# A change to a kernel

A Trainium2 kernel in Tile. Each change is traced through the code before it is run; then its result is given, and at the end why.

## The inputs

From the reference program:

~~~python
kernel_name = 'mk_adj_preln_d4_adj_64_1405c8'
~~~

The reference program's inputs, by name, type and shape:

~~~text
x: float32 [8, 2048, 64]
adj: float32 [2048, 2048]
L0_gnn_embedding: float32 [2048, 16]
L0_gnn_weight: float32 [16, 3, 64, 64]
L0_gnn_bias: float32 [16, 64]
L1_gnn_intervention_value: float32 [1, 64]
L1_gnn_W1: float32 [64, 128]
L1_gnn_b1: float32 [64]
L1_gnn_W2: float32 [64, 64]
L1_gnn_b2: float32 [64]
L2_gnn_w_nl: float32 [64, 2]
L2_gnn_b_nl: float32 [64]
L2_gnn_w_out: float32 [64, 64]
L2_gnn_b_out: float32 [64]
L3_gnn_a: float32 [128, 1]
~~~

## The kernel

This version passes the check below. Parts that the changes do not touch are left out, as marked.

~~~python
from contextlib import ExitStack, nullcontext
import concourse.bass as bass
import concourse.tile as tile
from concourse import mybir
from concourse.masks import make_identity
from concourse._compat import with_exitstack
F32 = mybir.dt.float32
F32R = mybir.dt.float32r
BF16 = mybir.dt.bfloat16
I32 = mybir.dt.int32
U8 = mybir.dt.uint8
U16 = mybir.dt.uint16
# ... lines 13 to 20 left out
def kernel_body(tc: tile.TileContext, *args):
    nc = tc.nc
    with tc.tile_pool(name="flagp", bufs=1) as flagp:
# ... lines 24 to 31 left out
        self._nc, self.on = tc.nc, ()
# ... lines 33 to 51 left out
def uniform_path(
# ... lines 53 to 68 left out
    b_out: bass.AP,
    a: bass.AP,
    out: bass.AP,
):
    nc = InOrder(tc)
    P = 128
    B, N, C = x.shape
    NP = B // 2
    NCH = N // P
    NB = N // 512
    D, K = weight.shape[0], weight.shape[1]
    DG = 512 // C
    G2 = 2 * NCH
    dram = ctx.enter_context(tc.tile_pool(name="dram", bufs=1, space=bass.MemoryType.DRAM))
    pro, prx = ExitStack(), ExitStack()
    psums = [pro.enter_context(tc.tile_pool(name="psump", bufs=1, space=bass.MemoryType.PSUM))]
    consts = ctx.enter_context(tc.tile_pool(name="consts", bufs=1))
    adjp = ctx.enter_context(tc.tile_pool(name="adjp", bufs=1))
    small = ctx.enter_context(tc.tile_pool(name="small", bufs=2))
# ... lines 88 to 94 stand in the diff
        return BT[:, m] if m < KEEP else BTs[m - KEEP]
    def btf(m):
        return BT.bitcast(F32)[:, m] if m < KEEP else BTs[m - KEEP].bitcast(F32)
    xs = [dram.tile([P, NCH, 2 * C], F32, name=f"xs{p}") for p in range(NP)]
    hs = [dram.tile([P, NCH, 2 * C], F32, name=f"hs{p}") for p in range(NP)]
    crowD = dram.tile([1, N], F32, name="crowD")
# ... lines 101 to 108 stand in the diff
    ] for layer in range(2)]
    def bank(tag, name):
        return psums[-1].tile([P, 512], F32, tag=tag, name=name)
    def keep_warm(tag, times):
        warm = bank(tag, "warm")
        for _ in range(times):
            nc.tensor.matmul(warm[:, :P], ones, ones, start=True, stop=True)
    def block(tag, name, bufs):
        return work.tile([P, 4, 2 * C], F32, tag=tag, name=name, bufs=bufs)
    ident = consts.tile([P, P], F32, name="ident")
    nc.gpsimd.memset(ident, 0.0)
    order = [nc.gpsimd.affine_select(
        out=ident, in_=ident, compare_op=ALU.not_equal, fill=1.0, base=0,
        pattern=[[-1, P]], channel_multiplier=1,
# ... lines 123 to 128 stand in the diff
        return slice(4 * nb, 4 * nb + 4)
    def rows_of(a, m):
        return a.rearrange("(b p t) n -> b t p n", p=P, t=4)[m // 4, m % 4]
# ... lines 132 to 137 left out
    def load_x(layer, p, nb, queue=nc.sync):
        acc = block("acc", f"acc_{layer}_{p}_{nb}", 2)
        fill_x(acc, layer, p, nb, queue)
        return acc
    def fill_x(acc, layer, p, nb, queue=nc.sync):
        if layer == 0:
            return queue.dma_start(runs(acc), runs_of(x, p, nb))
        return queue.dma_start(acc, xs[p][:, part(nb), :])
    def load_h(p, nb, name, pool):
        t = pool.tile([P, 4, 2 * C], F32, tag="hb", name=f"hb_{name}", bufs=hbufs[-1])
        nc.sync.dma_start(t, hs[p][:, part(nb), :])
        return t
# ... lines 150 to 162 left out
    def load_planes(layer, p, nb, pool):
        t = pool.tile([P, 512], F32, tag="hb", name=f"pt_{layer}_{p}_{nb}", bufs=hbufs[-1])
        pt = bits(t).rearrange("f (s n) -> f s n", s=2)
# ... lines 166 to 178 left out
    def load_crow(nb, name, tag="crow"):
        t = work.tile([P, 512], F32, tag=tag, name=f"crow_{name}", bufs=2)
        nc.sync.dma_start(t, crowD[:, nb * 512:(nb + 1) * 512].to_broadcast([P, 512]))
        return t
# ... lines 183 to 188 left out
    pending, later = [], []
    powers, firsts, variances, scales = [], [], [], []
    squares, lows, stored, products = [], [], [], []
    ahead = []
    def norm_stages(xt, name, done, out_):
        z = block("z", f"z_{name}", 3)
        g = groups(z)
        mean = small.tile([P, 8], F32, name="mean")
        nc.vector.tensor_reduce(each(mean), nodes(xt), axis=AX.X, op=ALU.add)
        for e in range(2):
            firsts.append(nc.vector.scalar_tensor_tensor(
                split(z)[:, :, e], each(mean)[:, :, e, None].to_broadcast([P, 4, C]), -1.0 / C,
                nodes(xt)[:, :, e], op0=ALU.mult, op1=ALU.add
            ))
        sq = block("sq", f"sq_{name}", 1)
        squares.append(nc.scalar.activation(sq, z, AF.Square))
        yield
        var = small.tile([P, 8], F32, name="var", bufs=3)
        nc.vector.tensor_reduce(var, groups(sq), axis=AX.X, op=ALU.add)
        variances.append(
            nc.vector.tensor_scalar(var, var, 1.0 / C, EPS, op0=ALU.mult, op1=ALU.add)
        )
        rstd = small.tile([P, 8], F32, name="rstd", bufs=3)
        powers.append(nc.gpsimd.tensor_tensor(rstd, var, mhalf, op=ALU.pow))
        yield
        h = z if out_ is None else out_
        scales.append(nc.vector.scalar_tensor_tensor(
            groups(h), g, 0.0, rstd[:, :, None].to_broadcast([P, 8, C]), op0=ALU.max, op1=ALU.mult
        ))
        done(h)
        yield
    def norm_relu(xt, name, done, out_=None):
        n = norm_stages(xt, name, done, out_)
        next(n)
        pending.append([n, 2])
    def go_on():
        with tc.issue_after(ahead.pop().ins) if ahead else nullcontext():
            for e in list(pending):
                next(e[0])
                e[1] -= 1
                if e[1] == 0:
                    pending.remove(e)
        if lastp:
            split_next()
        ahead.clear()
        if later:
            later.pop(0)()
    def all_done():
        while pending:
            go_on()
    copies, joined = [], []
    lastp = []
    hbufs = [2]
    def halves(src, name, pool=None, later=None):
        pool, bufs = (mids[-1], 6) if pool is None else (pool, 4)
        Hq = pool.tile([P, 4, 2 * C], F32R, tag="H", name=f"H_{name}", bufs=bufs)
        Lq = pool.tile([P, 4, 2 * C], F32R, tag="L", name=f"L_{name}", bufs=bufs)
        Hv, Lv = (split(a) if len(src.shape) == 4 else a for a in (Hq, Lq))
        copies.append(nc.scalar.copy(Hv, src))
        def rest():
            lows.append(nc.vector.tensor_tensor(Lv, src, Hv.bitcast(F32), op=ALU.subtract))
        rest() if later is None else later.append(rest)
        return Hq, Lq
    def scaled(ps, out, crow):
        crow, to = (a.rearrange("p (t q) -> p t q", t=4) for a in (crow, out))
# ... lines 254 to 258 left out
    def product(hl, nb, name, out, crow, fill={}, tag="mm"):
        ps = bank(tag, f"bv_{name}")
        chunks(ps, hl, nb, range(NCH), fill)
        return scaled(ps, out, crow)
    def chunks(ps, hl, nb, ms, fill={}):
        for m in ms:
            for i in range(2):
                nc.tensor.matmul(
                    ps, hl[m // 4][i][:, m % 4, :], bt(m)[:, nb * 512:(nb + 1) * 512],
                    start=(m == 0 and i == 0), stop=(m == NCH - 1 and i == 1),
                )
            if m in fill:
                fill[m]()
    def transposed(src, name):
        pt = psums[-1].tile([P, 4, P], F32, tag="tr", name=f"pt_{name}")
        for t in range(4):
            nc.tensor.transpose(pt[:, t, :], src(t), ident)
        return pt
    def to_feat(h, out, name):
        pt = transposed(lambda t: h[:, t, :], name)
        nc.scalar.copy(out, pt.rearrange("p t n -> p (t n)"))
# ... lines 280 to 282 left out
    def term(k, name):
        if k == 1:
            return l0t.tile([P, 512], F32, tag="t1", name=name, bufs=4)
        return l0f.tile([P, 512], F32, tag="tf", name=name, bufs=3)
    def t_rows(k, p, nb):
# ... lines 288 to 303 stand in the diff
    prox = prx.enter_context(tc.tile_pool(name="prox", bufs=1))
    emb = consts.tile([P, NCH, D], F32, name="emb")
    norm_order = tuple((p, nb) for nb in range(NB) for p in range(2))
    x01, x0s, loads = [], [], []
    def load_x01(queue):
        p, nb = norm_order[len(x01)]
        nm = f"x_{p}_{nb}"
        if p == 1:
            t = term(1, nm).rearrange("p (j f) -> p j f", j=4)
        else:
            t = block("acc" if nb < 2 else "crow", nm, 2)
# ... lines 315 to 318 left out
    cols = consts.tile([P, NCH, 1], F32, name="cols")
# ... lines 320 to 342 left out
    def sign(m):
        def half(hf):
            part_ = slice(hf * (N // 2), (hf + 1) * (N // 2))
            signs.append(nc.scalar.activation(bt(m)[:, part_], btf(m)[:, part_], AF.Sign))
        for hf in range(2):
            behind_a(lambda: half(hf), signs)
    crows = []
    def make_crow(nb):
        pg = transposed(lambda t: cols[:, 4 * nb + t, :].to_broadcast([P, P]), f"c_{nb}")
        tag = "crow" if nb < 2 else "acc"
        crow = work.tile([P, 512], F32, tag=tag, name=f"crow_{nb}", bufs=2)
# ... lines 354 to 399 left out
    def back(src, p, nb):
        pt = transposed(lambda t: src[:, t * P:(t + 1) * P], f"t1_{p}_{nb}")
        return halves(pt, f"t1_{p}_{nb}")
# ... lines 403 to 412 left out
    def stage(k, i):
        p, nb = norm_order[k]
# ... lines 415 to 422 left out
        if i == 1:
            behind_v(lambda: next(norms[k]))
        else:
            behind_a(lambda: behind_v(lambda: next(norms[k])), (squares, None, copies)[i])
# ... lines 427 to 434 left out
    def step(p, m, banks):
        for i in range(2):
            for nb, ps in enumerate(banks):
                last = nc.tensor.matmul(
                    ps, hls[p][m // 4][i][:, m % 4, :], bt(m)[:, nb * 512:(nb + 1) * 512],
                    start=(m == 0 and i == 0), stop=(m == NCH - 1 and i == 1),
# ... lines 441 to 447 stand in the diff
    pool_loads(order[0], (
        (row, 0), (row, 1), (xb, 2), (row, 2), (row, 3), (xb, 3), (row, 4),
# ... lines 450 to 455 left out
    behind_a(lambda: signs.append(nc.scalar.activation(
        bt(0)[:, :N // 2], btf(0)[:, :N // 2], AF.Sign
    )), signs)
    stage(0, 2)
    behind_v(lambda: signs.append(nc.vector.tensor_scalar(
        bt(0)[:, N // 2:], btf(0)[:, N // 2:], 0.0, None, op0=ALU.is_gt
# ... lines 462 to 508 left out
    t1T, hl1 = [], []
    for nb in range(NB):
# ... lines 511 to 518 left out
    for nb in range(3):
        to_TD(banks[1][nb], nb)
    nm = "0_1_3a"
    tx = work.tile([P, 512], F32, tag="z", name=f"t1T_{nm}", bufs=3)
    ps = bank("b1", f"bv_{nm}")
    for m in range(NCH):
        if m in (2, 7, 12):
            go_back(1 + m // 5)
        for i in range(2):
            nc.tensor.matmul(
                ps, hls[1][m // 4][i][:, m % 4, :], bt(m)[:, 3 * 512:],
                start=(m == 0 and i == 0), stop=(m == NCH - 1 and i == 1),
            )
    scaled(ps, tx, crows[3])
    store_t(1, 1, 3, tx)
    ahead.clear()
# ... lines 535 to 537 left out
    psums.append(tip.enter_context(tc.tile_pool(
        name="psumt", bufs=2, space=bass.MemoryType.PSUM, reuse_waits="tile"
    )))
# ... lines 541 to 547 stand in the diff
            t.rearrange("p (b c) -> p b c", b=2),
            bass.AP(tensor=src.tensor, offset=src.offset, ap=[[0, P], [0, 2], [1, C]]),
        )
    def col(src, width, name, t=None):
        t = consts.tile([P, width], F32, name=name) if t is None else t
        for hf in range(2):
            nc.sync.dma_start(t[hf * C:(hf + 1) * C, :], src)
        return t
    b2r = consts.tile([P, C], F32, name="b2r")
    nc.sync.dma_start(b2r, b2[None, :].to_broadcast([P, C]))
    b1c = consts.tile([P, 1], F32, name="b1c")
    b1s = consts.tile([P, 1], F32, name="b1s")
    def make_weights():
        col(b1[:, None], 1, "b1c", b1c)
        b2c = col(b2[:, None], 1, "b2c")
# ... lines 563 to 576 stand in the diff
        ps = psums[-1].tile([P, 4, P], F32, tag="tr", name="wP")
        b2b, bnb = b2c.to_broadcast([P, P]), bnl.to_broadcast([P, P])
# ... lines 579 to 594 stand in the diff
    w1e = consts.tile([P, P], F32, name="w1e")
    ivt = consts.tile([P, 1], F32, name="ivt")
    def feat(i, name):
        if i == 0:
            return term(1, name)
        return lastp[0].tile([P, 512], F32, tag="fm", name=name, bufs=4)
    two = (slice(0, C), slice(C, P))
    mapped = []
    def back_two(fTs, wmat, name):
        ps = psums[-1].tile([P, 2, 512], F32, tag="big", name=f"bn_{name}")
        for i, fT in enumerate(fTs):
            for t in range(4):
                for hf in range(2):
                    for bb in range(2):
                        at = t * P + hf * C
                        mapped.append(nc.tensor.matmul(
                            ps[two[hf], bb, (4 * i + t) * C:(4 * i + t + 1) * C],
                            fT[two[bb], at:at + C], wmat[two[bb], two[bb]],
# ... lines 613 to 616 left out
        ps = bank("mm", f"bn_{name}").rearrange("p (t f) -> p t f", t=4)
# ... lines 618 to 623 left out
    def begin_next(n, q):
# ... lines 625 to 627 left out
        nm = f"{layer}_{p}_{q}"
        hl, gT = ops.setdefault(n, ([], []))
# ... lines 630 to 632 left out
        pt = turned.pop(q) if q in turned else load_planes(1, p, q, lastp[0])
# ... lines 634 to 637 left out
    def first_operand(q):
        hl, gT = ops[0]
        hl.append(halves(back_whole(gT[q], w1e, f"u_{q}"), f"u_{q}"))
    def halve_two(n, q):
        if n < NP:
            hl, gT = ops[n]
            ps = back_two(gT[q:q + 2], w1e, f"u_{n}_{q}")
            for i in range(2):
                hl.append(halves(ps[:, 4 * i:4 * i + 4], f"u_{n}_{q + i}"))
    def rows4(r, times=4):
        return r.rearrange("p (b c) -> p b c", b=2)[:, None].to_broadcast([P, times, 2, C])
    def store_h(z, p, nb):
        nc.gpsimd.dma_start(hs[p][:, part(nb), :], z)
    def keep(p, nb, acc, name, more, store=store_h):
        norm_relu(acc, name, lambda z: store(z, p, nb))
        nc.gpsimd.tensor_tensor(nodes(acc), nodes(acc), more, op=ALU.add)
        kept.append(nc.gpsimd.dma_start(xs[p][:, part(nb), :], acc))
    t0s = []
    def restage(p, q):
        h = block("z", f"h_{p}_{q}", 3)
        nc.sync.dma_start(h, hs[p][:, part(q), :])
        t0s.append((h, p, q))
    def turn_t0():
        if t0s:
# ... lines 662 to 671 stand in the diff
    def make_emb(nb):
        if nb == 0:
            for hf in range(2):
                nc.vector.tensor_reduce(
# ... lines 676 to 737 stand in the diff
        bn = work.tile([P, 4, C], F32, tag="bn", name=f"bn_{p}_{nb}", bufs=1)
        nc.sync.dma_start(bn, biasD[:, part(nb), :])
        yt = block("z", f"yt_{p}_{nb}", 3)
# ... lines 741 to 746 left out
        x1s.append((p, nb, acc, yt, bn))
    def x1_add(to=None):
        p, nb, acc, yt, bn = x1s.pop(0)
        nc.vector.tensor_tensor(acc, acc, yt, op=ALU.add)
        nc.vector.tensor_tensor(
            nodes(acc), nodes(acc), bn[:, :, None, :].to_broadcast([P, 4, 2, C]), op=ALU.add
        )
# ... lines 754 to 830 stand in the diff
    psg = pgs.enter_context(tc.tile_pool(
        name="psumg", bufs=2, space=bass.MemoryType.PSUM, reuse_waits="tile"
    ))
    psl = pls.enter_context(tc.tile_pool(
        name="psuml", bufs=1, space=bass.MemoryType.PSUM, reuse_waits="tile"
# ... lines 836 to 842 stand in the diff
            for nb, ps in enumerate(lasts):
                multiply(
                    ps, hl[m // 4][i][:, m % 4, :], bt(m)[:, (nb + 1) * 512:(nb + 2) * 512],
                    start=(m == order_l[0] and i == 0), stop=(m == order_l[-1] and i == 1),
                )
    for m in order_l[:NCH - KEEP]:
        last_step(m)
    l0s.close()
    l0r.close()
# ... lines 852 to 868 stand in the diff
        for hf in range(2):
            nc.sync.dma_start(t2s[g % 2][two[hf]], TD[:, 2, :, cs].rearrange("b i n -> i b n"))
    gens, moved, pys = [], {}, []
    def gen_tile(g, i, h):
        pool = psg if not pys or len(gens) % 3 < 2 else psums[-1]
# ... lines 874 to 905 stand in the diff
        store_t(2, 3, nb, t)
    ahead.clear()
    pls.close()
    hlp.close()
    mids.pop()
    hbufs.append(1)
# ... lines 912 to 915 left out
    typ = typs.enter_context(tc.tile_pool(name="typ", bufs=1, reuse_waits="tile"))
    pys.append(ExitStack())
    psums.append(pys[0].enter_context(tc.tile_pool(
        name="psumy", bufs=1, space=bass.MemoryType.PSUM, reuse_waits="tile"
    )))
# ... lines 921 to 953 stand in the diff
                    ys[:, hf, 2 * T:2 * T + 2, :].rearrange("p s f -> p (s f)"), yp[:, hf]
                )
            if T == 1:
                nb, t = divmod(g, 4)
                yr = ys.rearrange("(x j) h u f -> j x h u f", j=4)
                yd = yD[nb][:, :, :, t].rearrange("t b (j h u) c -> j (t b) h u c", h=2, j=4)
                for j in range(4):
                    nc.gpsimd.dma_start(yd[j], yr[j][:, :, :, j * C:(j + 1) * C])
    def beside(g, at):
        if at == 0:
            split_next()
            go_on()
        elif x1s:
            x1_add()
        else:
            go_on()
        q = g // 4 - 1
        if g % 4 == 2 and q >= 0:
            if at == 0:
                turned[q] = load_planes(1, 0, q, typ)
            else:
                begin_next(0, q)
    def load_again(tag, count):
        t = wp.tile([P, count, N], F32R, tag=tag, name=f"BT_{tag}")
        for i in range(count):
            m = KEEP + len(BTs)
            BTs.append(t[:, i])
            nc.gpsimd.dma_start(bt(m), rows_of(MD, m))
    for g in range(NCH):
        if g + 1 < NCH:
            load_group(g + 1)
            if g + 2 < NCH:
                load_e(g + 2)
# ... lines 987 to 992 stand in the diff
        if g % 4 == 3:
            x1_load(0, g // 4)
        if g % 2 and g // 2 < KEEP:
# ... lines 996 to 1003 stand in the diff
    wps.close()
    l0.close()
    pys.pop().close()
    psums.pop()
    pgs.close()
    psums.append(ctx.enter_context(tc.tile_pool(
        name="psum", bufs=2, space=bass.MemoryType.PSUM, reuse_waits="tile"
    )))
    mids.append(ctx.enter_context(tc.tile_pool(name="hlq", bufs=1, reuse_waits="tile")))
    w1vT, w1eT, w2T, wos, w1v2, w1e2, r1e, rbo = (wl[:, i, :] for i in range(8))
# ... lines 1014 to 1019 stand in the diff
    while splits:
# ... lines 1021 to 1025 left out
    def test_load():
        if len(tested) == NCH * NB:
            return
        i, q = divmod(len(tested), NB)
        rows, part_ = slice(i * P, (i + 1) * P), slice(q * 512, (q + 1) * 512)
        st = lastp[0].tile([P, 512], F32, name="st", bufs=3)
        nc.sync.dma_start(st, adj[rows, part_])
        mt = lastp[0].tile([P, 512], BF16, name="mt", bufs=3)
        nc.sync.dma_start(mt, MD[part_, rows], transpose=True)
        tested.append((st, mt))
    def test(k):
        i, q = divmod(k, NB)
        st, mt = tested[k]
# ... lines 1039 to 1055 left out
    def step1(n, p, st, hl, gT):
        last = st == 2
        nm = f"1_{p}_{st}"
# ... lines 1059 to 1073 left out
        def finish_two(nb, ps):
            if not last:
                nc.vector.tensor_tensor(ps, ps, rows4(r1e, 8), op=ALU.add)
            for i in range(2):
                pn = ps[:, 4 * i:4 * i + 4]
# ... lines 1079 to 1108 left out
        fill = {}
        if st == 0:
            fill = {4: lambda: begin_next(n, 3)}
# ... lines 1112 to 1134 left out
        fill = {}
        if last and n + 1 < NP:
            fill = {5: lambda: begin_next(n + 1, 0), 11: lambda: begin_next(n + 1, 1)}
# ... lines 1138 to 1145 left out
        fill = {}
        if last and n + 1 < NP:
            fill = {6: lambda: begin_next(n + 1, 2), 9: lambda: halve_two(n + 1, 0)}
        elif last:
            fill = {
# ... lines 1151 to 1165 left out
    def first_step(hl, gT, crow_of, g_new, hl_new, nm, map_two, maps_two, finish_two, scale, add):
        two_ = [psums[-1].tile([P, 2, 512], F32, tag="big", name=f"bv2_{i}") for i in range(2)]
        sums = [two_[nb // 2][:, nb % 2] for nb in range(NB)]
        def crow(nb):
# ... lines 1170 to 1179 left out
        for nb in range(NB):
# ... lines 1181 to 1192 left out
        nc.on = ()
# ... lines 1194 to 1201 left out
    def layer1(n, p):
        hl, gT = ops[n]
        for st in range(3):
# ... lines 1205 to 1213 left out
        pn = back_two(es[g:g + count], wos, f"2_{g}")
# ... lines 1215 to 1229 left out
        p, nb = divmod(g, NB)
# ... lines 1231 to 1262 left out
        for nb in range(NB):
# ... lines 1264 to 1274 left out
        hl, _ = ops[n]
# ... lines 1276 to 1286 left out
        for nb in range(NB):
# ... lines 1288 to 1305 left out
            e = lastp[0].tile([P, 512], F32, tag="st", name=f"e_{nm}", bufs=3)
# ... lines 1307 to 1314 left out
    for _ in range(3):
# ... lines 1316 to 1341 left out
):
    nc = tc.nc
    P = 128
    B, N, C = x.shape
    NP = B // 2
    NCH = N // P
    NB = N // 512
    D, K = weight.shape[0], weight.shape[1]
    DG = 512 // C
    G2 = 2 * NCH
    consts = ctx.enter_context(tc.tile_pool(name="g_consts", bufs=1))
    adjp = ctx.enter_context(tc.tile_pool(name="g_adjp", bufs=1))
    work = ctx.enter_context(tc.tile_pool(name="g_work", bufs=2))
    small = ctx.enter_context(tc.tile_pool(name="g_small", bufs=2))
    dram = ctx.enter_context(tc.tile_pool(name="g_dram", bufs=1, space=bass.MemoryType.DRAM))
# ... lines 1357 to 1360 left out
        return work.tile([P, NCH, 2 * C], F32, tag="nm", name=name)
    def feat_tile(name):
        return work.tile([P, N], F32, tag="fm", name=name)
    def blk(tag, name, parts=P):
        return work.tile([parts, 512], F32, tag=tag, name=name)
    def bank(tag, name):
        return psum.tile([P, 512], F32, tag=tag, name=name)
# ... lines 1368 to 1373 left out
    def load_x(layer, p):
        xt = work.tile([P, NCH, 2 * C], F32, tag="x", name=f"x_{layer}_{p}")
        if layer == 0:
            for bb in range(2):
                nc.sync.dma_start(
                    xt[:, :, bb * C:(bb + 1) * C], x[2 * p + bb].rearrange("(j p) c -> p j c", p=P)
                )
        else:
            nc.sync.dma_start(xt, xs[p])
        return xt
# ... lines 1384 to 1395 left out
    def norm_relu(xt, name, pad=0):
        if pad:
            h = work.tile([P, NCH, 2, C + pad], F32, tag="nm", name=f"h_{name}")
            hg = h.rearrange("p j b c -> p (j b) c")[:, :, :C]
        else:
            h = node_tile(f"h_{name}")
            hg = groups(h)
        mean = small.tile([P, G2], F32, name="mean")
        nc.vector.tensor_reduce(mean, groups(xt), axis=AX.X, op=ALU.add)
        nc.vector.tensor_scalar(mean, mean, 1.0 / C, None, op0=ALU.mult)
        nc.vector.tensor_tensor(hg, groups(xt), spread(mean, C), op=ALU.subtract)
        var = small.tile([P, G2], F32, name="var")
        for q in range(4):
            sq = blk("blkb", f"sq_{name}_{q}")
            nc.scalar.activation(sq.rearrange("p (g c) -> p g c", c=C), hg[:, 8 * q:8 * q + 8, :], AF.Square)
            nc.vector.tensor_reduce(
                var[:, 8 * q:8 * q + 8], sq.rearrange("p (g c) -> p g c", c=C), axis=AX.X, op=ALU.add
            )
        nc.vector.tensor_scalar(var, var, 1.0 / C, EPS, op0=ALU.mult, op1=ALU.add)
        rstd = small.tile([P, G2], F32, name="rstd")
        nc.gpsimd.tensor_tensor(rstd, var, mhalf, op=ALU.pow)
        nc.vector.scalar_tensor_tensor(
            hg, hg, 0.0, spread(rstd, C), op0=ALU.max, op1=ALU.mult
        )
        return h
    def adj_mm(v, nb, name):
        ps = bank("mm", f"av_{name}_{nb}")
# ... lines 1423 to 1427 left out
        for nb in range(NB):
# ... lines 1429 to 1458 left out
        for hf in range(2):
# ... lines 1460 to 1480 left out
    def two_halves(src, width, name, pool=None):
        t = (pool or consts).tile([P, width], F32, name=name)
        for hf in range(2):
            nc.sync.dma_start(t[hf * C:(hf + 1) * C, :], src)
        return t
    def row(src, reps, name, pool=None):
# ... lines 1487 to 1489 left out
    def block_diag_T(src, name, pool=None):
        st = blk("blka", f"st_{name}", C)
        for hf in range(2):
            nc.sync.dma_start(st[:, hf * C:(hf + 1) * C], src)
        ps = bank("tr", f"ps_{name}")
# ... lines 1495 to 1497 left out
        for hf in range(2):
# ... lines 1499 to 1509 left out
        for hf in range(2):
# ... lines 1511 to 1517 left out
        ps = bank("tr", "ps_r1e")
# ... lines 1519 to 1524 left out
        ps = bank("tr", "ps_b1s")
# ... lines 1526 to 1529 left out
        ivt = consts.tile([1, 2 * C], F32, name="ivt")
        for hf in range(2):
# ... lines 1532 to 1545 left out
        nm = f"0_{p}"
        t1T = feat_tile(f"t1T_{p}")
        t1 = node_tile(f"t1_{p}")
        for nb in range(NB):
# ... lines 1550 to 1568 left out
        for nb in range(NB):
# ... lines 1570 to 1595 left out
        ps = psum.tile([P, 4, 2 * C], F32, tag="big", name=f"bn_{name}")
# ... lines 1597 to 1605 left out
        steps = 3
# ... lines 1607 to 1609 left out
        for nb in range(NB):
# ... lines 1611 to 1645 left out
        for nb in range(NB):
# ... lines 1647 to 1655 left out
        for nb in range(NB):
# ... lines 1657 to 1687 left out
        E = l3p.tile([P, NCH, 2], F32, name="E")
# ... lines 1689 to 1692 left out
        nc.scalar.activation(E, s2, AF.Exp, bias=qe_col)
# ... lines 1694 to 1699 left out
        nc.vector.tensor_tensor(hg, hg, spread(Ef, C), op=ALU.mult)
# ... lines 1701 to 1769 left out
    nxt = {}
    nxt["x"] = x_next
    nxt["h"] = norm_relu(x_next, "0_0")
    for n in range(4 * NP):
# ... lines 1774 to 1777 left out
        if layer == 3 and p == 0:
            l3p = l3.enter_context(tc.tile_pool(name="g_l3p", bufs=2))
            ones = l3p.tile([P, P], F32, name="ones", bufs=1)
# ... lines 1781 to 1784 left out
        xt, h, sc = nxt["x"], nxt["h"], nxt.get("sc")
# ... lines 1786 to 1816 left out
    arrays, args = {}, []
# ... lines 1818 to 1821 left out
    for i, (shape, dtype) in enumerate(_OUTS):
# ... lines 1823 to 1829 left out
~~~

## The check

Each version is built for the chip and then run in the instruction-level simulator with its race detector on. The run must end, and the outputs must be finite and agree with the reference within bounds. A version can fail by a data race, a semaphore race, a deadlock, NaN or inf, wrong values, a read of memory that it has not written, or a refusal by the build. The simulator fills memory that was never written with NaN and refuses most reads of bytes that still belong to an earlier tile. Tile gives a tile its slot at its first write; tiles of one tag take their slots in the order in which the code first writes them, while other ready work may be reordered; a deadlock over slots is found when the kernel is built. The race detector takes semaphore waits and drains, with what follows from them, as order. Queue order serves between TensorE's matmuls and transposes, except in the row-tile case below; on another engine it does not order a compute instruction's write after an earlier compute instruction's read, whatever the distance. It also counts as data races, when nothing orders them, two engines on one PSUM bank and 32-partition quadrant, reads included; two matmuls from different row tiles of one tiling mode into one bank and quadrant; and two Pool instructions in which different Q7 cores both read or both write the same 16 partitions, the cores being counted from each operand's start partition. A wait on an engine's compute instruction covers its earlier compute instructions. Most reads of SBUF or PSUM bytes last written under another tensor's name are refused, padding included.

## Change 1, to the kernel above

~~~diff
--- before.py
+++ after.py
@@ -88,7 +88,7 @@
     work = ctx.enter_context(tc.tile_pool(name="work", bufs=2))
     rights, mids = [ExitStack()], []
     adjh = rights[0].enter_context(tc.tile_pool(name="adjh", bufs=1, side="right"))
-    KEEP = 4
+    KEEP = 3
     BT = adjp.tile([P, KEEP, N], F32R, name="BT")
     BTs = [adjh.tile([P, N], F32R, name=f"BT_{m}") for m in range(KEEP, NCH)]
     def bt(m):
@@ -101,8 +101,8 @@
     biasD = dram.tile([P, NCH, C], F32, name="biasD")
     TD = dram.tile([B, K, C, N], F32, name="TD")
     yD = [dram.tile([4, B, 32, 4, C], F32, name=f"yD{nb}") for nb in range(NB)]
-    embD = dram.tile([P, NCH, P + C], F32, name="embD")
-    wgD = dram.tile([P, D, 2 * P], F32, name="wgD")
+    embD = dram.tile([P, NCH, P], F32, name="embD")
+    wgD = dram.tile([2 * D, 4, K * D * C], F32, name="wgD")
     MD = dram.tile([N, N], BF16, name="MD")
     hp = [[
         dram.tile([NB, 2, P, 512], U16, name=f"hp{layer}_{p}") for p in range(NP)
@@ -123,6 +123,8 @@
     )]
     ones = consts.tile([P, P], F32, name="ones")
     nc.vector.memset(ones, 1.0)
+    onesr = bt(NCH - 1)[:, :P]
+    nc.vector.tensor_copy(onesr, ones)
     mhalf = consts.tile([P, 8], F32, name="mhalf")
     nc.gpsimd.memset(mhalf, -0.5)
     def part(nb):
@@ -288,16 +290,12 @@
         return TD[2 * p:2 * p + 2, k, :, nb * 512:(nb + 1) * 512]
     def store_t(k, p, nb, t):
         (nc.gpsimd if k else nc.scalar).dma_start(t_rows(k, p, nb), t)
-    def norm_0(p, nb, also=None, xt=None):
+    def norm_0(p, nb, also, xt):
         def done(z):
-            if also is not None:
-                also(z)
-            stored.append(
-                (nc.gpsimd if xt is None else nc.scalar).dma_start(hs[p][:, part(nb), :], z)
-            )
-        if xt is not None:
-            return norm_stages(xt, f"0_{p}_{nb}", done, None)
-        norm_relu(x0s.pop(0), f"0_{p}_{nb}", done)
+            also(z)
+            if p < 2:
+                stored.append(nc.scalar.dma_start(hs[p][:, part(nb), :], z))
+        return norm_stages(xt, f"0_{p}_{nb}", done, None)
     hlp = ExitStack()
     mids.append(hlp.enter_context(tc.tile_pool(name="hlp", bufs=1)))
     chain, kept = [], []
@@ -441,7 +439,20 @@
                 )
         return last
     banks = [[bank(f"b{4 * p + nb}", f"bv_{p}_{nb}a") for nb in range(4 - p)] for p in range(2)]
-    keep_warm("tr", 34)
+    keep_warm("tr", 14)
+    side = [bank(f"b{i}", f"side_{i}") for i in range(4)]
+    def beside_ones(rows, width, times):
+        for i in range(times):
+            r = i % (P // rows)
+            nc.tensor.matmul(
+                side[r][:, :width], onesr[rows * r:rows * r + rows],
+                onesr[rows * r:rows * r + rows, :width], start=True, stop=True,
+            )
+    beside_ones(64, P, 32)
+    beside_ones(P, P, 8)
+    beside_ones(64, C, 16)
+    beside_ones(32, P, 16)
+    keep_warm("tr", 8)
     for _ in range(2):
         load_x01(nc.sync)
     row, dia, xb = load_adj, load_dg, lambda k: load_x01(nc.gpsimd)
@@ -541,7 +552,6 @@
     l0s, l0r = ExitStack(), ExitStack()
     l0f = l0s.enter_context(tc.tile_pool(name="l0f", bufs=1))
     l0q = l0r.enter_context(tc.tile_pool(name="l0q", bufs=1, side="right"))
-    wgs = l0q.tile([P, D, 2 * P], F32, name="wgs")
     wD = dram.tile([P, 8, P], F32, name="wD")
     def fill_row(t, src):
         nc.sync.dma_start(
@@ -563,14 +573,16 @@
         bnl = col(b_nl[:, None], 1, "bnl")
         wn = col(w_nl, 2, "wnl")
         ws = consts.tile([P, 1], F32, name="wsum")
-        raw = block("z", "wz0", 3)
+        raw, tr = (block("acc", f"wz{i}", 2) for i in range(2))
         nc.gpsimd.memset(raw, 0.0)
+        row = work.tile([P, P], F32, tag="bn", name="row_o", bufs=1)
+        fill_row(row, b_out)
+        col(iv.rearrange("o c -> c o"), 1, "ivt", ivt)
         for i, w in enumerate((w1[:, :C], w1[:, C:], w2, w_out)):
             for hf in range(2):
                 hs_ = slice(hf * C, (hf + 1) * C)
                 nc.sync.dma_start(raw[hs_, i, hs_], w)
         yield
-        tr, pr = (block("z", f"wz{i}", 3) for i in (1, 2))
         nc.vector.tensor_copy(tr, transposed(lambda t: raw[:, t, :], "wT"))
         nc.vector.tensor_copy(w1e, tr[:, 1])
         yield
@@ -579,16 +591,15 @@
         pairs = ((raw[:, 2], tr[:, 0]), (raw[:, 2], tr[:, 1]), (b2b, tr[:, 1]), (bnb, tr[:, 3]))
         for i, (lhsT, rhs) in enumerate(pairs):
             nc.tensor.matmul(ps[:, i, :], lhsT, rhs, start=True, stop=True)
+        pr = term(0, "wz2").rearrange("p (i n) -> p i n", i=4)
         nc.vector.tensor_copy(pr, ps)
         p1 = bank("tr", "wb1s")
         nc.tensor.matmul(p1[:, :1], tr[:, 0], b2c, start=True, stop=True)
         nc.vector.tensor_tensor(b1s, p1[:, :1], b1c, op=ALU.add)
-        fill_row(raw[:, 0, :], b_out)
-        nc.vector.tensor_tensor(pr[:, 3, :], pr[:, 3, :], raw[:, 0, :], op=ALU.add)
+        nc.vector.tensor_tensor(pr[:, 3, :], pr[:, 3, :], row, op=ALU.add)
         nc.vector.tensor_scalar(wn, wn, INV_SQRT2, None, op0=ALU.mult)
         nc.vector.tensor_tensor(ws, wn[:, 0:1], wn[:, 1:2], op=ALU.add)
         nc.vector.tensor_scalar(tr[:, 3, :], tr[:, 3, :], ws, None, op0=ALU.mult)
-        col(iv.rearrange("o c -> c o"), 1, "ivt", ivt)
         nc.gpsimd.dma_start(wD[:, 0:4], tr)
         nc.gpsimd.dma_start(wD[:, 4:8], pr)
         yield
@@ -662,10 +673,10 @@
             h, p, nb = t0s.pop(0)
             t0T = to_feat(h, term(0, f"t0T_{p}_{nb}"), f"t0_{p}_{nb}")
             store_t(0, p, nb, t0T)
-    rows_ = [consts.tile([P, 1], F32, name=f"rows_{hf}") for hf in range(2)]
+    rows_ = [consts.tile([P, 1], F32, name=f"rows_{hf}") for hf in range(3)]
     e4s = []
     def repeat_emb(nb):
-        e4 = block("z", f"e4_{nb}", 3).rearrange("p t (r d) -> p t r d", r=8)
+        e4 = block("sq", f"e4_{nb}", 1).rearrange("p t (r d) -> p t r d", r=8)
         for r in range(8):
             nc.gpsimd.tensor_copy(e4[:, :, r], emb[:, part(nb), :])
         e4s.append(e4)
@@ -676,62 +687,65 @@
                     rows_[hf], ident.rearrange("p (r h d) -> p h r d", h=2, d=D)[:, hf],
                     axis=AX.XY, op=ALU.add,
                 )
+            nc.vector.tensor_tensor(rows_[2], rows_[0], rows_[1], op=ALU.subtract)
         e4 = e4s.pop(0)
-        et = term(0, f"et_{nb}").rearrange("p (t n) -> p t n", t=4)
         pt = transposed(lambda t: e4[:, t].rearrange("p r d -> p (r d)"), f"e_{nb}")
-        nc.scalar.copy(et, pt)
-        nc.scalar.dma_start(embD[:, part(nb), :P], et)
-        e2 = term(0, f"e2_{nb}")[:, :4 * C].rearrange("p (t j n) -> p (t j) n", t=4, j=4)
-        ev = et.rearrange("p t (j h n) -> p h (t j) n", j=4, h=2)
-        nc.vector.tensor_scalar(e2, ev[:, 0], rows_[0], None, op0=ALU.mult)
-        nc.vector.scalar_tensor_tensor(e2, ev[:, 1], rows_[1], e2, op0=ALU.mult, op1=ALU.add)
-        nc.gpsimd.dma_start(embD[:, part(nb), P:], e2.rearrange("p (t j) n -> p t (j n)", t=4))
+        eh = l0f.tile([P, 512], F32R, tag="tf", name=f"eh_{nb}", bufs=3)
+        el = term(0, f"el_{nb}")
+        parts(el, eh, pt.rearrange("p t n -> p (t n)"))
+        nc.gpsimd.dma_start(embD[:, part(nb), :], el.rearrange("p (t n) -> p t n", t=4))
+    def parts(out, high, src):
+        nc.scalar.copy(high, src)
+        nc.vector.tensor_scalar(out, src, rows_[1], None, op0=ALU.mult)
+        nc.vector.scalar_tensor_tensor(
+            out, high.bitcast(F32), rows_[2], out, op0=ALU.mult, op1=ALU.add
+        )
     def make_wg():
-        wr = []
+        wr = {}
         for k, tag in ((2, "acc"), (0, "acc"), (1, "sq")):
-            wr.append(work.tile([P, 512], F32, tag=tag, name=f"wr_{k}", bufs=1 + (tag == "acc")))
+            wr[k] = work.tile([P, 512], F32, tag=tag, name=f"wr_{k}", bufs=1 + (tag == "acc"))
             nc.sync.dma_start(
-                wr[-1], weight[:, k].rearrange("d (g i) o -> d g (i o)", g=8)
+                wr[k], weight[:, k].rearrange("d (g i) o -> d g (i o)", g=8)
             )
         pick = work.tile([P, 8, 2, D], F32, tag="bn", name="pick", bufs=1)
         for up in range(2):
             nc.vector.tensor_copy(pick[:, :, up], ident.rearrange("p (d g) -> p g d", g=8))
         yield
-        for k, t in zip((2, 0, 1), wr):
+        nc.vector.tensor_tensor(wr[0], wr[0], wr[2], op=ALU.subtract)
+        nc.vector.tensor_scalar(wr[2], wr[2], 2.0, None, op0=ALU.mult)
+        for k in (2, 0, 1):
             ps = psums[-1].tile([P, 2, 512], F32, tag="wt", name=f"wt_{k}")
-            rows = t.rearrange("p (i o) -> p i o", i=8)
+            if k == 2:
+                rows = wr[k].rearrange("p (i u r o) -> p r i u o", u=2, r=4, o=8)
+            else:
+                rows = wr[k].rearrange("p (i r o) -> p r i o", r=4, o=D)
             for g in range(8):
                 for r in range(4):
                     nc.tensor.matmul(
                         ps[32 * r:32 * r + 32, g // 4, (g % 4) * P:(g % 4 + 1) * P],
-                        pick[:, g].rearrange("p u d -> p (u d)"), rows[:, :, D * r:D * r + D],
+                        pick[:, g].rearrange("p u d -> p (u d)"), rows[:, r],
                         start=(g % 4 == 0), stop=(g % 4 == 3),
                     )
-            pv = ps.rearrange("p a f -> p (a f)").rearrange("p (q o) -> p o q", o=D)
-            to = [wgs[:, :, q * C:(q + 1) * C] for q in range(4)]
+            pv = ps.rearrange("p a f -> p (a f)")
+            if k != 1:
+                st = l0q.tile([P, D, 1 + (k < 2), C], F32, tag=f"wst{k}", name=f"wst_{k}")
+            hq = l0q.tile([P, D, C], F32R, tag="whq", name=f"whq_{k}")
             if k == 2:
-                for q, hf in ((2, 0), (3, 1)):
-                    nc.vector.tensor_scalar(
-                        to[q], pv, rows_[hf], 2.0, op0=ALU.mult, op1=ALU.mult
+                for u in range(2):
+                    parts(
+                        st.rearrange("p (j u) z i -> p u j (z i)", u=2)[:, u],
+                        hq.rearrange("p (j u) i -> p u j i", u=2)[:, u],
+                        pv.rearrange("p (i u j) -> p u j i", u=2, j=8)[:, u],
                     )
             else:
-                nc.vector.tensor_scalar(to[k], pv, rows_[0], None, op0=ALU.mult)
-            if k == 0:
-                nc.vector.scalar_tensor_tensor(
-                    to[0], to[2], -0.5, to[0], op0=ALU.mult, op1=ALU.add
-                )
+                parts(st[:, :, k], hq, pv.rearrange("p (i o) -> p o i", o=D))
+            if k:
+                f0 = (k - 1) * 2 * D * C
+                for r in range(4):
+                    sv = st[32 * r:32 * r + 32].rearrange("p o k i -> p (o k i)")
+                    nc.sync.dma_start(wgD[:, r, f0:f0 + sv.shape[1]], sv)
             yield
-        nc.gpsimd.dma_start(wgD, wgs)
-        yield
     wg_steps = make_wg()
-    def source(kind, p, q):
-        if kind == "b":
-            t = l0q.tile([P, 512], F32, tag="hb", name=f"t1b_{q}", bufs=hbufs[-1])
-            nc.sync.dma_start(t, t_rows(1, p, q))
-            return lambda: back(t, p, q)
-        h = load_h(p, q, f"0_{p}_{q}", l0q)
-        t0s.append((h, p, q))
-        return lambda: halves(h, f"0_{p}_{q}")
     x1s = []
     def x1_load(p, nb):
         acc = load_x(0, p, nb)
@@ -754,77 +768,86 @@
         keep(p, nb, acc, f"1_{p}_{nb}", b2r[:, None, None].to_broadcast([P, 4, 2, C]),
              lambda z, p, nb: to(z) if to else splits.append(lambda: store_planes(z, 1, p, nb)))
     steps = make_weights()
-    rounds = [("b", 0), ("b", 1), ("a", 2), ("b", 2), ("a", 3), ("b", 3)]
-    hl, rows_c, t1T_0 = hl1, [], t1T
+    rounds = [("b", 0), ("a", 2), ("b", 1), ("b", 2), ("a", 3), ("b", 3)]
+    crows_t = crows[:2] + [l0q.tile([P, 512], F32, name=f"cr_{nb}") for nb in (2, 3)]
+    for nb in (2, 3):
+        nc.gpsimd.tensor_copy(crows_t[nb], crows[nb])
+    hl_of = {("b", 0): hl1, **{key: [] for key in rounds[1:]}}
+    zs_t, t1b, t1_of, acts = {}, {}, {}, {}
+    def at(i, m, f, *args):
+        acts.setdefault((i, m), []).append(lambda: f(*args))
     def load_ahead(i):
-        rows_c.append(load_crow(i % 4, f"0_{i}"))
-        if i < 8:
-            x0s.append(load_x(0, 2 + i // 4, i % 4))
-        if i // 4 in (2, 4):
-            restage(i // 8 - 1, i % 4)
+        b, q = divmod(i, 4)
+        if b in (0, 3):
+            x0s.append(load_x(0, 2 if b == 0 else 3, q))
+        elif b == 1:
+            t1b[q] = work.tile([P, 512], F32, tag="z", name=f"t1b_{q}", bufs=3)
+            nc.sync.dma_start(t1b[q], t_rows(1, 1, q))
+        if b in (2, 4):
+            restage(b // 2 - 1, q)
+    def half(p, q):
+        z = zs_t[p, q]
+        hl_of["a", p].append(halves(z, f"0_{p}_{q}"))
+        t0s.append((z, p, q))
+    def turn(p, q):
+        hl_of["b", p].append(back(t1b[q] if p == 1 else t1_of[p, q], p, q))
+    def store_chunk(m):
+        nc.gpsimd.dma_start(rows_of(MD, m), btf(m))
+    for p, b in ((2, 0), (3, 12)):
+        for q, (i, m) in enumerate(((b + 1, 5), (b + 2, 5), (b + 3, 9), (b + 4, 2))):
+            at(i, m, half, p, q)
+    for p, places in (
+        (1, ((5, 8), (6, 8), (7, 5), (7, 10))), (2, ((9, 8), (10, 8), (11, 5), (11, 10))),
+        (3, ((17, 8), (18, 8), (19, 8), (20, 4))),
+    ):
+        for q, place in enumerate(places):
+            at(*place, turn, p, q)
+    for i in (1, 2, 3, 4, 8, 9, 10, 11, 13, 14, 15, 16, 17, 18, 19, 20):
+        at(i, 12, turn_t0)
+    at(16, 14, turn_t0)
+    for q in range(NB):
+        at(3 + q, NCH, repeat_emb, q)
+        at(4 + q, 6 if q == 0 else 3, make_emb, q)
+        at(q, NCH, store_t, 1, 0, q, t1T[q])
+    at(4, -1, next, steps)
+    at(6, 6, next, steps)
+    at(6, 13, next, steps)
+    at(8, -1, next, wg_steps)
+    for i, m in ((9, 4), (10, 4), (11, 2)):
+        at(i, m, next, wg_steps)
+    for k, m in enumerate(range(KEEP, NCH)):
+        at(5 + k, NCH, store_chunk, m)
+    def act(i, m):
+        for f in acts.pop((i, m), ()):
+            f()
     load_ahead(0)
     nc.on = ("tensor", "vector", "scalar", "gpsimd", "sync")
     for n, (kind, p) in enumerate(rounds):
-        after = rounds[n + 1] if n + 1 < len(rounds) else None
         own = kind == "a"
-        nxt, srcs, t1T = [], {}, []
-        for nb in range(NB if after else 1):
+        for nb in range(NB if n + 1 < len(rounds) else 1):
             i = 4 * n + nb
             nm = f"0_{p}_{nb}{kind}"
-            crow = rows_c.pop(0)
-            waiting = len(t0s)
-            load_ahead(i + 1)
-            if after and not own:
-                srcs[nb] = source(*after, nb)
-            if i < 8:
-                norm_0(2 + i // 4, nb)
-            if i < 4:
-                repeat_emb(i)
-            elif i == 8:
-                next(wg_steps)
-            elif i == 12:
-                next(steps)
-            fill = {}
-            if 0 < i < 5:
-                fill[4] = lambda i=i: make_emb(i - 1)
-            elif i == 14:
-                fill[3] = fill[14] = lambda: next(steps)
-            elif 9 <= i < 12:
-                fill[4] = lambda: next(wg_steps)
-            def make(q, src):
-                return lambda: nxt.append(src[q]())
-            def turn(q, tiles, p):
-                return lambda: nxt.append(back(tiles[q], p, q))
-            if own and nb > 0:
-                fill[8] = turn(nb - 1, t1T, p)
-            elif after and not own:
-                if nb in (1, 2):
-                    fill[8] = make(nb - 1, srcs)
-                elif nb == 3:
-                    fill[6] = make(2, srcs)
-                    fill[10] = make(3, srcs)
-            if kind == "b" and nb == 0 and n and rounds[n - 1][0] == "a":
-                fill[4] = late
-            if waiting:
-                fill[12] = turn_t0
-            t = product(hl, nb, nm, term(1 if own else 2, f"t{2 - own}T_{nm}"), crow, fill=fill)
+            fill = {m: (lambda m=m: act(i, m)) for j, m in list(acts) if j == i and 0 <= m < NCH}
+            if n in (0, 3):
+                pn = 2 if n == 0 else 3
+                norm = norm_0(pn, nb, lambda z, key=(pn, nb): zs_t.update({key: z}), x0s.pop(0))
+                next(norm)
+                for m in (3, 7):
+                    fill[m] = lambda f=fill.get(m, lambda: None): (next(norm), f())
+            if i < 20:
+                load_ahead(i + 1)
+            act(i, -1)
+            t = product(
+                hl_of[kind, p], nb, nm, term(1 if own else 2, f"t{2 - own}T_{nm}"), crows_t[nb],
+                fill=fill,
+            )
             store_t(1 if own else 2, p, nb, t)
             if own:
-                t1T.append(t)
-            if i == 12:
-                next(wg_steps)
-            go_on()
-            go_on()
-            if i < NB:
-                store_t(1, 0, i, t1T_0[i])
-            elif 8 <= i < 8 + NCH - KEEP:
-                nc.gpsimd.dma_start(rows_of(MD, i - 8 + KEEP), btf(i - 8 + KEEP))
-        if own:
-            def late(nxt=nxt, t1T=t1T, p=p):
-                nxt.append(back(t1T[3], p, 3))
-        if after:
-            hl = nxt
-    all_done()
+                t1_of[p, nb] = t
+            act(i, NCH)
+    assert not acts and not t0s and not pending
+    hl = hl_of["b", 3]
+    ahead.clear()
     tip.close()
     psums.pop()
     pgs, pls = ExitStack(), ExitStack()
@@ -836,7 +859,7 @@
     ))
     multiply = nc.tensor.matmul
     lasts = [psl.tile([P, 512], F32, tag=f"l{nb}", name=f"bv_3_{nb}c") for nb in range(1, NB)]
-    crow_l = rows_c + [load_crow(2, "l_2"), load_crow(3, "l_3", "acc")]
+    crow_l = [crows_t[1], load_crow(2, "l_2"), load_crow(3, "l_3", "acc")]
     order_l = tuple(range(KEEP, NCH)) + tuple(range(KEEP))
     def last_step(m):
         for i in range(2):
@@ -852,17 +875,22 @@
     rights.pop().close()
     wps = ExitStack()
     wp = ctx.enter_context(tc.tile_pool(name="wp", bufs=1, side="right", reuse_waits="tile"))
-    wg = wp.tile([P, D, 2 * P], F32, tag="A", name="wg")
+    wg = wp.tile([P, 2, K * D * C], F32R, tag="A", name="wg")
     w1s = [wp.tile([P, P, C], F32, tag="BC"[i], name=f"w1_{i}") for i in range(2)]
-    w2 = wp.tile([P, C, C], F32, tag="D", name="w2")
-    nc.sync.dma_start(wg, wgD)
+    w2 = wp.tile([P, P, C // 2], F32, tag="D", name="w2")
     typ0 = wps.enter_context(tc.tile_pool(name="typ0", bufs=1, side="right", reuse_waits="tile"))
     tts = [typ0.tile([P, B, P], F32, name="tt_0")]
     t2s = [typ0.tile([P, B, P], F32, name="t2_0")]
     es_ = {}
     def load_e(g):
-        es_[g] = typ0.tile([P, P + C], F32, tag="E", name=f"E_{g}", bufs=2)
-        nc.sync.dma_start(es_[g], embD[:, g])
+        es_[g] = typ0.tile([P, P], F32R, tag="E", name=f"E_{g}", bufs=3)
+        nc.gpsimd.dma_start(es_[g], embD[:, g])
+    def load_wg():
+        for i in range(8):
+            rho, c = divmod(i, 4)
+            nc.gpsimd.dma_start(
+                wg[D * i:D * i + D], wgD[D * (c // 2):D * (c // 2) + D, 2 * rho:2 * rho + 2]
+            )
     def load_group(g):
         cs = slice(g * P, (g + 1) * P)
         nc.sync.dma_start(tts[g % 2], TD[:, :2, :, cs].rearrange("b k i n -> (k i) b n"))
@@ -874,32 +902,37 @@
         tag = "gen" if pool is psg else "genx"
         gens.append(pool.tile([P, 2, 512], F32, tag=tag, name=f"gen_{g}_{i}_{h}"))
         return gens[-1]
+    def all_rows(ps, e):
+        multiply(ps[:, 0, :2], e, e[:, :2], start=True, stop=True)
     def make_w(g, i):
         e = es_[g]
         ps = [gen_tile(g, i, h) for h in range(2)]
-        if i < 4:
-            w, per, at = w1s[g % 2], 4, 4 * i
-            wide, row, cols_ = P, e[:, :P], slice(0, P)
-        else:
-            w, per, at = w2, 8, 8 * (i - 4)
-            wide, row, cols_ = C, e[:, P:], slice(P, 2 * P)
-        for o in range(per):
-            for r in range(4):
-                rs = slice(32 * r, 32 * r + 32)
+        if i % 3 == 1:
+            all_rows(ps[0], e)
+        k2 = i > 3
+        n0 = 8 * (i - 4 if k2 else i)
+        for o in range(8):
+            q, n = divmod(n0 + o, D // 2 if k2 else D)
+            at = 2 * D * C * k2 + n * P
+            for r in range(2):
+                rs = two[r]
                 multiply(
-                    ps[r // 2][:, r % 2, o * wide:(o + 1) * wide],
-                    wg[rs, at + o, cols_], row[rs, :], start=True, stop=True,
+                    ps[r].rearrange("p a f -> p (a f)")[:, o * P:(o + 1) * P],
+                    wg[rs, q, at:at + P], e[rs, :], start=True, stop=True,
                 )
+        w, per = (w2, D) if k2 else (w1s[g % 2], 2 * D)
         for h in range(2):
-            to = w.rearrange("p n (r o) -> p r n o", r=4)[:, 2 * h:2 * h + 2, :, at:at + per]
-            src = ps[h].rearrange("p r (o n) -> p r n o", o=per)
-            moved[h] = (nc.vector.tensor_copy, nc.scalar.copy)[h](to, src)
+            src = ps[h].rearrange("p a f -> p (a f)").rearrange("p (o n) -> p n o", o=8)
+            moved[h] = (nc.vector.tensor_copy, nc.scalar.copy)[h](
+                w[:, :, per * h + n0:per * h + n0 + 8], src
+            )
     load_e(0)
     load_e(1)
+    load_wg()
     load_group(0)
     for k, m in enumerate(order_l[NCH - KEEP:]):
         last_step(m)
-        for i in ((0, 1), (2, 3), (4,), (5,))[k]:
+        for i in ((0, 1), (2, 3), (4, 5))[k]:
             make_w(0, i)
     for nb in range(1, NB):
         t = scaled(lasts[nb - 1], term(1, f"t2T_0_3_{nb}c"), crow_l[nb - 1])
@@ -921,33 +954,44 @@
     tts.append(typ.tile([P, B, P], F32, name="tt_1"))
     t2s.append(typ.tile([P, B, P], F32, name="t2_1"))
     yps, yss = {}, {}
-    def apply_k(g, u, k, hfs=(0, 1)):
+    def apply_k(g, u, k):
         T, s_ = divmod(u, 2)
         yp, tt, t2 = yps[g, T], tts[g % 2], t2s[g % 2]
         wa = w1s[g % 2].rearrange("p (j q) o -> p q j o", j=4)
-        wb = w2.rearrange("p (j n) o -> p n j o", j=4)
-        for hf, t in ((hf, t) for hf in hfs for t in range(4)):
-            n_ = 8 * T + 4 * s_ + t
-            q_ = D * hf + n_
-            lhsT, rhs = ((tt, wa[:, q_]), (t2[two[hf]], wb[two[hf], n_]))[k]
+        wb = w2.rearrange("p (j q) o -> p q j o", j=4)
+        def one(hf, t, lhsT, rhs, cs, start, stop):
+            q_ = D * hf + 8 * T + 4 * s_ + t
+            out = yp[32 * t:32 * t + 32, hf, s_ * 4 * C:(s_ + 1) * 4 * C]
             multiply(
-                yp[32 * t:32 * t + 32, hf, s_ * 4 * C:(s_ + 1) * 4 * C],
-                lhsT.rearrange("p b (j q) -> p (b j) q", j=4)[:, :, q_], rhs,
-                start=(k == 1 and s_ == 0), stop=(k == 0 and s_ == 1),
+                out.rearrange("p (j o) -> p j o", j=4)[:, :, cs],
+                lhsT.rearrange("p b (j q) -> p (b j) q", j=4)[:, :, q_], rhs[:, q_],
+                start=start, stop=stop,
             )
+        if k == 0:
+            for hf in range(2):
+                for t in range(4):
+                    one(hf, t, tt, wa, slice(0, C), False, s_ == 1)
+            return
+        for t in range(4):
+            for par in range(2):
+                cs = slice(32 * par, 32 * par + 32)
+                one(
+                    par ^ (k - 1), t, t2[two[par]], wb[two[par]], cs, k == 1 and s_ == 0, False
+                )
     def apply_w(g, i):
         T = i // 3
         if i in (0, 3):
             yps[g, T] = psums[-1].tile([P, 2, 512], F32, tag="yb", name=f"yb_{g}_{T}")
         u = 2 * T
-        if i == 3 * T:
+        if i % 3 == 0:
             apply_k(g, u, 1)
             apply_k(g, u + 1, 1)
         else:
-            apply_k(g, u + i % 3 - 1, 0)
+            for k in (2, 0):
+                apply_k(g, u + i % 3 - 1, k)
         if i in (2, 5):
             if T == 0:
-                yss[g] = typ.tile([P, 2, 4, 4 * C], F32, tag="ys", name=f"ys_{g}", bufs=2)
+                yss[g] = typ0.tile([P, 2, 4, 4 * C], F32, tag="ys", name=f"ys_{g}", bufs=2)
             ys, yp = yss[g], yps[g, T]
             for hf in range(2):
                 (nc.scalar.copy, nc.vector.tensor_copy)[hf](
@@ -987,6 +1031,8 @@
         for i in range(6):
             if g + 1 < NCH:
                 make_w(g + 1, i)
+            elif i % 3 == 1:
+                all_rows(gen_tile(g + 1, i, 0), es_[g])
             apply_w(g, i)
             if i in (1, 4):
                 beside(g, i // 4)
@@ -996,8 +1042,7 @@
             nc.gpsimd.dma_start(rows_of(MD, g // 2), btf(g // 2))
         if g == NCH - 2:
             BTs.clear()
-            load_again("A", 2)
-            load_again("B", 4)
+            load_again("A", 3)
     nc.on = ("tensor", "gpsimd")
     typs.close()
     hbufs.append(2)
@@ -1014,6 +1059,7 @@
     lastp.append(ctx.enter_context(tc.tile_pool(name="lastp", bufs=1)))
     last_z = []
     x1_add(last_z.append)
+    load_again("B", 4)
     load_again("C", 4)
     load_again("D", 2)
     all_done()
~~~

### Trace

**Step 1. Hunks in order.**
- `KEEP` 4→3: one adjacency chunk moves from `BT` (left) to `adjh` (right).
- `embD`, `wgD`: new shapes.
- `onesr`: a view of the last chunk, filled by VectorE.
- `norm_0`: keeps only the staged form.
- Warm-up: `beside_ones` writes PSUM tags b0..b3 from 32-, 64- and 128-row slices.
- `make_weights`: scratch goes to tags "acc", "bn", "tf".
- `make_emb`, `make_wg`: high/low splits through `parts`; tags "tf", "whq", "wst".
- Rounds: a table `acts`; tags "z", "H", "L", "t1", "sq".
- `wg`, `w2`, `E`: new layouts; 64-row matmuls and `all_rows` in `make_w`.
- `apply_k`, `apply_w`: the k=2 term is split into passes 1 and 2; "ys" moves to `typ0`.
- `load_again`: counts 3, 4, 4, 2.

**Step 2. Warm-up.** `onesr` lies in `BTs[12]`, and `nc.vector.tensor_copy(onesr, ones)` writes it before the matmuls read it. The adjacency load into that tile comes later under the same name, so Tile makes it wait for those reads. Could two row tiles of one mode share a bank? `side[r]` follows `r = i % (P // rows)`: 64-row mode sends r=0 to b0 and r=1 to b1, and 32-row mode sends r=0..3 to b0..b3. Each mode keeps one row tile per bank. The `banks` tiles, though created earlier, are first written later and take the slots after `side`.

**Step 3. Split of the embedding.** D=16, C=64, K=3. `parts` computes `src*rows_[1] + high*rows_[2]`, with `rows_[2] = rows_[0]-rows_[1]`. Rows of half 0 get high; rows of half 1 get src−high. `rows_` is written at `make_emb(0)`, placed at (4, 6), while `wg_steps` begins at (8, -1), so the scalars exist in time. `embD` rows alternate high and low every 16 partitions.

**Step 4. `wgD`.** For k=2, `f0 = 2048` and `sv` is [32, 1024]; for k=1, `f0 = 0` and `sv` is [32, 2048] from the tile that k=0 also filled. Columns 0..3071 are all written, for r=0..3. `load_wg` with i=4·rho+c reads wgD rows 16·(c//2): c=0,1 high, c=2,3 low. Against E's high, low, high, low this gives all four partial products over 64 rows. The F32→F32R casts go through `nc.gpsimd.dma_start`, which the Trainium skill's DMA page allows for casts.

**Step 5. Slots in the rounds.** Could "H" (6 slots) lock up? The 7th H is made at (3, 9); it needs `hl1[0]`, last read at i=3, m=3. The 8th, at (4, 2), needs `hl1[1]`, finished in i=3. For (b,1), the fourth piece at (7, 10) needs the second piece of (a,2), last read at i=7, m=7. For "z" (3 slots): z(2,0) is released by `turn_t0` at (1, 12), before z(2,3) at i=3; `t1b[3]`, loaded at i=6, needs `t1b[0]`, turned at (5, 8). Every release comes first in code order.

**Step 6. Space after the rounds.** `wp` holds A = 2·3072·4 = 24 KiB, B and C 32 each, D 16: 104 KiB, equal to the 13 chunks of 8 KiB that `adjh` held. `load_again` returns 3+4+4+2 = 13 chunks. `typ0` grows by 16 KiB for "ys", taken out of `typ`, and `adjp` shrinks by 8 KiB. The full total cannot be formed from the printed lines.

**Step 7. `make_w`.** For i=0, o=0..7: q=0, `at`=n·128, and the output columns fill two banks per tile, one tile per row half r. A slot that changes row half between tiles has the evacuating copy between them. For k2 (i=4, 5), 128 weight columns are two output channels u=0,1, so `w2` has partitions (u, i), all 128 nodes, and 32 channel columns. Layout and readers agree: `wb[two[par]]` serves channels 32·par onward.

**Step 8. Row tiles in `yp`.** Pass 1 writes par 0 to hf 0 and par 1 to hf 1; pass 2 crosses them. Thus bank hf receives both row tiles in the same quadrant. Is anything between them? `if i % 3 == 1: all_rows(ps[0], e)` puts a 128-row matmul between pass 1 (i=0, 3) and pass 2 (i=1, 4), and for the last group the `elif i % 3 == 1` does the same. `nc.on` included "tensor" when the rounds began. A full-array matmul shares rows with both tiles, so queue order through it plausibly serves. As for flags, `start` is only at pass 1 with s_=0; later columns find clear bits and overwrite, then k=0 adds. That agrees.

**Step 9. When `w2` is read and rewritten.** There is one `w2` for all groups, unlike `w1s[g % 2]`. The loop is:
`make_w(g + 1, i)` then `apply_w(g, i)`.
By hand for g=0:
- i=0: pass 1 for u=0, 1 reads `w2` of group 0.
- i=1, 2: pass 2 for u=0, 1 reads `w2` of group 0, untouched since `make_w(1, 0..2)` writes `w1s[1]`.
- i=3: pass 1 for u=2, 3 reads `w2` of group 0.
- i=4: `make_w(1, 4)` has `k2 = i > 3` true and n0=0. It copies into `w2[:, :, 0:8]` and `w2[:, :, 16:24]` for all 128 nodes, with group 1's weights. Then `apply_w(0, 4)` runs `for k in (2, 0): apply_k(g, 2, k)`, and pass 2 reads `wb[two[par]][:, q_]`, all 32 columns.
- i=5: `make_w(1, 5)` rewrites columns 8:16 and 24:32; then pass 2 for u=3 reads a `w2` that is wholly group 1's.

Is a second copy hidden somewhere? `w, per = (w2, D) if k2` names the same tile. Before the change both reads for T=1 stood at `if i == 3 * T`, ahead of the i=4 write; splitting them moved half past it.

**Step 10. Consequence.** Tile follows code order: the copies wait for pass 1's reads, and pass 2 waits for the copies. The bytes are ordered and finite, so neither race nor NaN arises. For g=7 the same happens with group 8's weights; g=15 has no `make_w` and is right. In groups 0..14, each T=1 node gets half of its channels' k=2 term with another node group's generated weights, fully at u=3 and in 16 of 32 columns at u=2. The result goes through `yD` into layer 0's residual and onward.

**Step 11. Remaining places.** `load_again("A", 3)` at g=14 follows the last `make_w(15, 5)` that reads `wg`. "B" is loaded after group 14's use of `w1s[0]`. `order_l[NCH - KEEP:]` has 3 entries, matching `((0, 1), (2, 3), (4, 5))`.

**Step 12. Weighing.** The stale-order read of `w2` is certain on every schedule and gives finite, wrong numbers. The row-tile order through `all_rows` and the unprinted space total are lesser risks that might be met earlier. The forecast is a run that ends with outputs beyond the bounds.

Verdict before the run: it gives wrong values (chance of passing: 6 in 100).

### Result

The version failed with a data race.

~~~text
PsumBankConflict: PSUM bank conflict (core 0): PE WRITE(yb_0_0_2637) and the earlier PE WRITE(yb_0_0_2637) both use PSUM bank 5, partitions 0-31, and nothing orders them: the earlier instruction is PE instruction #1511 and engine PE is only synchronized with PE instructions through #1501. PSUM collision: two Tensor Engine matmuls from different row tiles (stationary operands at SBUF partitions 64 and 0, tiling mode 64x32) write the same PSUM bank quadrant (partitions 0-31 and 0-31) without ordering. The PE array runs different row tiles of one tiling mode concurrently; on trn2 this is NRT error 1004 (PSUM_COLLISION) at 4 or more fp32 columns per matmul and silently wrong sums at 1-2 columns.
Prior Instruction I-2647 :  PE Matmult out=[dt.float32@yb_0_0_2637_set+800:[[1024, 32], [64, 4], [1, 32]]] in=[dt.float32@w2_2427_set+262784:[[4096, 64], [1024, 4], [1, 32]], dt.float32@t2_0_2432_set+65556:[[1024, 64], [32, 32]]] start_tensor_calc=False stop_tensor_calc=False tile_size=(64, 32) tile_position=(64, 0) 
Current Instruction I-2675 :  PE Matmult out=[dt.float32@yb_0_0_2637_set+512:[[1024, 32], [64, 4], [1, 32]]] in=[dt.float32@w2_2427_set+512:[[4096, 64], [1024, 4], [1, 32]], dt.float32@t2_0_2432_set+16:[[1024, 64], [32, 32]]] start_tensor_calc=False stop_tensor_calc=False tile_size=(64, 32) tile_position=(0, 0) 
~~~

## Trying a fix

The prior write, `yb_0_0` +800, is bank hf 1, s_=1, par 1: pass 1, rows 64-127. The current one, +512, is hf 1, s_=0, par 0: pass 2, rows 0-63. Both use t=0. `par ^ (k - 1)` sets this off by crossing row halves into one bank. Step 8 relied on `all_rows`, but a matmul between them is queue order only; semaphores reach #1501, ten before #1511, likely through a `gen` evacuation. A wait alone would leave step 9's fault: `w2` is rewritten before pass 2 at i=4, 5. A repair can keep each row half in its own bank and read `w2` by i=3. Making the bank `par`, with hf inside it (2·2·4·32 = 512 columns), supplies both; `k=0` splits its channels and the evacuation restores the `ys` layout.

~~~diff
--- before.py
+++ after.py
@@ -960,23 +960,14 @@
         wa = w1s[g % 2].rearrange("p (j q) o -> p q j o", j=4)
         wb = w2.rearrange("p (j q) o -> p q j o", j=4)
-        def one(hf, t, lhsT, rhs, cs, start, stop):
+        for hf, t, par in ((hf, t, par) for hf in range(2) for t in range(4) for par in range(2)):
             q_ = D * hf + 8 * T + 4 * s_ + t
-            out = yp[32 * t:32 * t + 32, hf, s_ * 4 * C:(s_ + 1) * 4 * C]
+            cs = slice(32 * par, 32 * par + 32)
+            at = (2 * hf + s_) * 2 * C
+            lhsT, rhs = ((tt, wa[:, q_, :, cs]), (t2[two[par]], wb[two[par], q_]))[k]
             multiply(
-                out.rearrange("p (j o) -> p j o", j=4)[:, :, cs],
-                lhsT.rearrange("p b (j q) -> p (b j) q", j=4)[:, :, q_], rhs[:, q_],
-                start=start, stop=stop,
+                yp[32 * t:32 * t + 32, par, at:at + 2 * C].rearrange("p (j o) -> p j o", j=4),
+                lhsT.rearrange("p b (j q) -> p (b j) q", j=4)[:, :, q_], rhs,
+                start=(k == 1 and s_ == 0 and hf == 0), stop=(k == 0 and s_ == 1 and hf == 1),
             )
-        if k == 0:
-            for hf in range(2):
-                for t in range(4):
-                    one(hf, t, tt, wa, slice(0, C), False, s_ == 1)
-            return
-        for t in range(4):
-            for par in range(2):
-                cs = slice(32 * par, 32 * par + 32)
-                one(
-                    par ^ (k - 1), t, t2[two[par]], wb[two[par]], cs, k == 1 and s_ == 0, False
-                )
     def apply_w(g, i):
         T = i // 3
@@ -988,6 +979,5 @@
             apply_k(g, u + 1, 1)
         else:
-            for k in (2, 0):
-                apply_k(g, u + i % 3 - 1, k)
+            apply_k(g, u + i % 3 - 1, 0)
         if i in (2, 5):
             if T == 0:
@@ -996,5 +986,8 @@
             for hf in range(2):
                 (nc.scalar.copy, nc.vector.tensor_copy)[hf](
-                    ys[:, hf, 2 * T:2 * T + 2, :].rearrange("p s f -> p (s f)"), yp[:, hf]
+                    ys[:, :, 2 * T:2 * T + 2, :].rearrange(
+                        "p h s (j v o) -> p v h (s j) o", v=2, j=4
+                    )[:, hf],
+                    yp[:, hf].rearrange("p (h x o) -> p h x o", h=2, o=32),
                 )
             if T == 1:
~~~

Every 64-row matmul with par 0 now writes bank 0 and every one with par 1 bank 1, so no two row tiles of one mode meet. One start per bank and quadrant precedes all its other columns, each written once and then added to. All `w2` reads precede `make_w(g + 1, 4)`. Tile sizes are unchanged. New risks are the strided evacuation view and twice as many k=0 matmuls; a fault later in the run, hidden so far, weighs more. Chance of passing: 66 in 100.

The patched version passed the check.

The pass bears out that, with bank `par` bound to one row half, the race is gone and the regrouped evacuation restores the layout; it was not run on a chip. The patch cures the fault. A bank for each row half was not the only repair for the race: a semaphore wait or a drain between the two passes would order the writes too, though the reads of `w2` would still need their own repair. The patch gives up the separate pass 2 and the single full-width `k=0` matmul, now two of 32 channels per `j`. Both `all_rows` calls remain and order nothing needed here. No run tested the earlier `w2` reads alone.

## Why change 1 failed

The deciding rule is the check's, repeated in the message: queue order does not serve between TensorE writes from different row tiles of one mode into one bank and quadrant. Only a semaphore wait or a drain, with what follows from it, does, and the full-row matmul counted for nothing. Before the change `t2[two[hf]]` wrote bank hf alone, so each bank met one 64-row tile, and the full-row `k=0` matmuls were of another tiling mode.

The Trainium skill's PSUM page says that colliding row tiles raise error 1004 or give silently wrong sums. Whether the full-row matmul in between keeps them apart on a chip is not shown by this run, so harm there is unclear.

The trace in hindsight. Step 8 went wrong. It found that "bank hf receives both row tiles in the same quadrant", then closed with "queue order through it plausibly serves". It assumed that a 128-row matmul between two row tiles orders them. The check's own text allows TensorE queue order "except in the row-tile case below" and counts semaphore waits and drains; `multiply(ps[:, 0, :2], e, e[:, :2], start=True, stop=True)` is neither. Asking which wait covered pass 1 would have shown none on its last writes.

Step 12 then ranked this below the `w2` fault, although group 0 reaches it at i=1 and `make_w(1, 4)` comes only at i=4.

Step 9's fault holds by the code. No run showed it, since the check stopped earlier. The patched version lacks it: `apply_k(g, u, 1)` and `apply_k(g, u + 1, 1)` at i=3 read both par halves for both node halves before `make_w(g + 1, 4)` writes `w2`.

To carry over. When a change splits a contraction over 64-row tiles, list for each PSUM bank and quadrant the row tiles that write it, and require a semaphore wait or drain, or what follows from them, between different ones of one tiling mode. An intervening full-row matmul did not count as order for this checker.
